# DLRM tower with early table lookups sharing the MLP PSUM banks: semaphore accounting of those banks in the last, peeled block

A Trainium2 kernel in raw Bass, reviewed for correctness before it was run.

## The reference

~~~python
import numpy as np
import jax
import jax.numpy as jnp
def _softmax(x, axis=-1):
    return jax.nn.softmax(x, axis=axis)
def _gelu(x):
    return jax.nn.gelu(x, approximate=True)
def _silu(x):
    return jax.nn.silu(x)
def _sigmoid(x):
    return jax.nn.sigmoid(x)
def _layernorm(x, axis=-1, eps=1e-05):
    m = jnp.mean(x, axis=axis, keepdims=True)
    v = jnp.var(x, axis=axis, keepdims=True)
    return (x - m) / jnp.sqrt(v + eps)
def _scatter_add(tgt, idx, src, axis=0):
    return tgt.at[idx].add(src)
def _segment_sum(src, seg, n):
    return jax.ops.segment_sum(src, seg, n)
kernel_name = 'mk_dlrm_tower_d1_rec_r8_f79c23'
def setup_inputs(seed: int=0):
    np.random.seed(seed)
    _w = jnp.asarray
    def _rec_inputs():
        import jax
        import jax.numpy as jnp
        _tk = jax.random.key(seed)
        ids = jnp.stack([jax.random.randint(jax.random.fold_in(_tk, 200 + f), (2048,), 0, v, jnp.int32) for f, v in enumerate([1000, 12500, 1000, 125000, 1250, 1000, 12500, 12500, 1000, 1250, 1250, 1000, 1000, 1250, 12500, 1000, 12500, 1000, 12500, 12500, 1000, 1000, 1250, 1000, 1250, 1000])], axis=1)
        tbl_0 = 0.05 * jax.random.normal(jax.random.fold_in(_tk, 500 + 0), (1000, 128), jnp.float32)
        tbl_1 = 0.05 * jax.random.normal(jax.random.fold_in(_tk, 500 + 1), (12500, 128), jnp.float32)
        tbl_2 = 0.05 * jax.random.normal(jax.random.fold_in(_tk, 500 + 2), (1000, 128), jnp.float32)
        tbl_3 = 0.05 * jax.random.normal(jax.random.fold_in(_tk, 500 + 3), (125000, 128), jnp.float32)
        tbl_4 = 0.05 * jax.random.normal(jax.random.fold_in(_tk, 500 + 4), (1250, 128), jnp.float32)
        tbl_5 = 0.05 * jax.random.normal(jax.random.fold_in(_tk, 500 + 5), (1000, 128), jnp.float32)
        tbl_6 = 0.05 * jax.random.normal(jax.random.fold_in(_tk, 500 + 6), (12500, 128), jnp.float32)
        tbl_7 = 0.05 * jax.random.normal(jax.random.fold_in(_tk, 500 + 7), (12500, 128), jnp.float32)
        tbl_8 = 0.05 * jax.random.normal(jax.random.fold_in(_tk, 500 + 8), (1000, 128), jnp.float32)
        tbl_9 = 0.05 * jax.random.normal(jax.random.fold_in(_tk, 500 + 9), (1250, 128), jnp.float32)
        tbl_10 = 0.05 * jax.random.normal(jax.random.fold_in(_tk, 500 + 10), (1250, 128), jnp.float32)
        tbl_11 = 0.05 * jax.random.normal(jax.random.fold_in(_tk, 500 + 11), (1000, 128), jnp.float32)
        tbl_12 = 0.05 * jax.random.normal(jax.random.fold_in(_tk, 500 + 12), (1000, 128), jnp.float32)
        tbl_13 = 0.05 * jax.random.normal(jax.random.fold_in(_tk, 500 + 13), (1250, 128), jnp.float32)
        tbl_14 = 0.05 * jax.random.normal(jax.random.fold_in(_tk, 500 + 14), (12500, 128), jnp.float32)
        tbl_15 = 0.05 * jax.random.normal(jax.random.fold_in(_tk, 500 + 15), (1000, 128), jnp.float32)
        tbl_16 = 0.05 * jax.random.normal(jax.random.fold_in(_tk, 500 + 16), (12500, 128), jnp.float32)
        tbl_17 = 0.05 * jax.random.normal(jax.random.fold_in(_tk, 500 + 17), (1000, 128), jnp.float32)
        tbl_18 = 0.05 * jax.random.normal(jax.random.fold_in(_tk, 500 + 18), (12500, 128), jnp.float32)
        tbl_19 = 0.05 * jax.random.normal(jax.random.fold_in(_tk, 500 + 19), (12500, 128), jnp.float32)
        tbl_20 = 0.05 * jax.random.normal(jax.random.fold_in(_tk, 500 + 20), (1000, 128), jnp.float32)
        tbl_21 = 0.05 * jax.random.normal(jax.random.fold_in(_tk, 500 + 21), (1000, 128), jnp.float32)
        tbl_22 = 0.05 * jax.random.normal(jax.random.fold_in(_tk, 500 + 22), (1250, 128), jnp.float32)
        tbl_23 = 0.05 * jax.random.normal(jax.random.fold_in(_tk, 500 + 23), (1000, 128), jnp.float32)
        tbl_24 = 0.05 * jax.random.normal(jax.random.fold_in(_tk, 500 + 24), (1250, 128), jnp.float32)
        tbl_25 = 0.05 * jax.random.normal(jax.random.fold_in(_tk, 500 + 25), (1000, 128), jnp.float32)
        _rk = jax.random.fold_in(_tk, 7)
        r_dense_features = -0.000520686 + 1.00062 * jax.random.normal(jax.random.fold_in(_rk, 101), (2048, 128), jnp.float32)
        W_top1 = 0.0405887 * jax.random.normal(jax.random.fold_in(_tk, 801), (607, 512), jnp.float32)
        W_top2 = 0.0441942 * jax.random.normal(jax.random.fold_in(_tk, 802), (512, 256), jnp.float32)
        W_top3 = 0.0625 * jax.random.normal(jax.random.fold_in(_tk, 803), (256, 1), jnp.float32)
        b_top1 = jnp.zeros((512,), jnp.float32)
        b_top2 = jnp.zeros((256,), jnp.float32)
        return (r_dense_features, ids, tbl_0, tbl_1, tbl_2, tbl_3, tbl_4, tbl_5, tbl_6, tbl_7, tbl_8, tbl_9, tbl_10, tbl_11, tbl_12, tbl_13, tbl_14, tbl_15, tbl_16, tbl_17, tbl_18, tbl_19, tbl_20, tbl_21, tbl_22, tbl_23, tbl_24, tbl_25, W_top1, b_top1, W_top2, b_top2, W_top3)
    r_dense_features, ids, tbl_0, tbl_1, tbl_2, tbl_3, tbl_4, tbl_5, tbl_6, tbl_7, tbl_8, tbl_9, tbl_10, tbl_11, tbl_12, tbl_13, tbl_14, tbl_15, tbl_16, tbl_17, tbl_18, tbl_19, tbl_20, tbl_21, tbl_22, tbl_23, tbl_24, tbl_25, W_top1, b_top1, W_top2, b_top2, W_top3 = _rec_inputs()
    def _L0_rec_setup():
        import jax, jax.numpy as jnp
        import numpy as np
        NUM_SPARSE = 26
        EMBED_DIM = 128
        BATCH = 2048
        key = jax.random.key(seed)
        k1, k2 = jax.random.split(key)
        dense_features = jax.random.normal(k1, (BATCH, EMBED_DIM), dtype=jnp.float32)
        sparse_features = jax.random.normal(k2, (BATCH, NUM_SPARSE, EMBED_DIM), dtype=jnp.float32)
        return {'dense_features': dense_features, 'sparse_features': sparse_features}
    _L0_rec_all = _L0_rec_setup()
    _L0_rec_in = {k: v for k, v in _L0_rec_all.items() if k in ()}
    del _L0_rec_all
    return {'r_dense_features': r_dense_features, 'ids': ids, 'tbl_0': tbl_0, 'tbl_1': tbl_1, 'tbl_2': tbl_2, 'tbl_3': tbl_3, 'tbl_4': tbl_4, 'tbl_5': tbl_5, 'tbl_6': tbl_6, 'tbl_7': tbl_7, 'tbl_8': tbl_8, 'tbl_9': tbl_9, 'tbl_10': tbl_10, 'tbl_11': tbl_11, 'tbl_12': tbl_12, 'tbl_13': tbl_13, 'tbl_14': tbl_14, 'tbl_15': tbl_15, 'tbl_16': tbl_16, 'tbl_17': tbl_17, 'tbl_18': tbl_18, 'tbl_19': tbl_19, 'tbl_20': tbl_20, 'tbl_21': tbl_21, 'tbl_22': tbl_22, 'tbl_23': tbl_23, 'tbl_24': tbl_24, 'tbl_25': tbl_25, 'W_top1': W_top1, 'b_top1': b_top1, 'W_top2': W_top2, 'b_top2': b_top2, 'W_top3': W_top3}
def reference(r_dense_features, ids, tbl_0, tbl_1, tbl_2, tbl_3, tbl_4, tbl_5, tbl_6, tbl_7, tbl_8, tbl_9, tbl_10, tbl_11, tbl_12, tbl_13, tbl_14, tbl_15, tbl_16, tbl_17, tbl_18, tbl_19, tbl_20, tbl_21, tbl_22, tbl_23, tbl_24, tbl_25, W_top1, b_top1, W_top2, b_top2, W_top3):
    import jax
    import jax.numpy as jnp
    def _L0_rec_ref(dense_features, sparse_features):
        import jax, jax.numpy as jnp
        import numpy as np
        NUM_SPARSE = 26
        EMBED_DIM = 128
        BATCH = 2048
        F = NUM_SPARSE + 1
        combined = jnp.concatenate([dense_features[:, None, :], sparse_features], axis=1)
        interactions = jnp.einsum('bfd,bgd->bfg', combined, combined)
        iu, ju = jnp.triu_indices(F, k=1)
        interactions_flat = interactions[:, iu, ju]
        return jnp.concatenate([dense_features, interactions_flat], axis=1)
    e = jnp.stack([tbl_0[ids[:, 0]], tbl_1[ids[:, 1]], tbl_2[ids[:, 2]], tbl_3[ids[:, 3]], tbl_4[ids[:, 4]], tbl_5[ids[:, 5]], tbl_6[ids[:, 6]], tbl_7[ids[:, 7]], tbl_8[ids[:, 8]], tbl_9[ids[:, 9]], tbl_10[ids[:, 10]], tbl_11[ids[:, 11]], tbl_12[ids[:, 12]], tbl_13[ids[:, 13]], tbl_14[ids[:, 14]], tbl_15[ids[:, 15]], tbl_16[ids[:, 16]], tbl_17[ids[:, 17]], tbl_18[ids[:, 18]], tbl_19[ids[:, 19]], tbl_20[ids[:, 20]], tbl_21[ids[:, 21]], tbl_22[ids[:, 22]], tbl_23[ids[:, 23]], tbl_24[ids[:, 24]], tbl_25[ids[:, 25]]], axis=1)
    z = _L0_rec_ref(r_dense_features, e)
    z = z.reshape(z.shape[0], -1)
    h = jnp.concatenate([z, r_dense_features], axis=1)
    h = jnp.maximum(h @ W_top1 + b_top1, 0.0)
    h = jnp.maximum(h @ W_top2 + b_top2, 0.0)
    y = h @ W_top3
    return y
_drawn_inputs = setup_inputs
def setup_inputs(seed=0):
    import zlib
    import numpy as np
    out = dict(_drawn_inputs(seed))
    spreads = {'b_top1': (0.0, 0.1), 'b_top2': (0.0, 0.1)}
    factors = {}
    for name, (base, spread) in spreads.items():
        noise = np.random.default_rng([zlib.crc32(name.encode()), seed]).standard_normal(out[name].shape)
        drawn = base * np.exp(spread * noise) if base else spread * noise
        out[name] = jnp.asarray(drawn.astype(out[name].dtype))
    for name, factor in factors.items():
        out[name] = (out[name] * factor).astype(out[name].dtype)
    return out
~~~

## The kernel before

This version deadlocked:

~~~text
DeadlockException: Deadlock detected!
simulate(): machine quiescent with 13 timeline(s) still parked — deadlock:
  core 0 I-3050: parked on SemWait { wait: SyncWait { sync_type: semaphore, id: 148, ant_name: Some("mlp_copied"), wait_mode: sem_ge_imm, wait_value: Some(35), wait_reg: None }, receive_overhead_ns: 12 }
  core 0 I-3650: parked on SemWait { wait: SyncWait { sync_type: semaphore, id: 147, ant_name: Some("mlp_full"), wait_mode: sem_ge_imm, wait_value: Some(19), wait_reg: None }, receive_overhead_ns: 8 }
  core 0 I-3651: parked on DeviceAcquire { device: Engine { engine: Activation, component: WAIT_STAGE }, role: OTHER, parts: DeviceParts { mask: 65535, mode: 0 } }
  core 0 I-3653: parked on DeviceAcquire { device: Engine { engine: Activation, component: WAIT_STAGE }, role: OTHER, parts: DeviceParts { mask: 65535, mode: 0 } }
  core 0 I-3654: parked on DeviceAcquire { device: Engine { engine: Activation, component: WAIT_STAGE }, role: OTHER, parts: DeviceParts { mask: 65535, mode: 0 } }
  core 0 I-3656: parked on DeviceAcquire { device: Engine { engine: Activation, component: WAIT_STAGE }, role: OTHER, parts: DeviceParts { mask: 65535, mode: 0 } }
  core 0 I-4372: parked on SemWait { wait: SyncWait { sync_type: semaphore, id: 148, ant_name: Some("mlp_copied"), wait_mode: sem_ge_imm, wait_value: Some(37), wait_reg: None }, receive_overhead_ns: 7 }
[cut]
~~~

~~~python
import numpy as np
import concourse.bass as bass
from concourse import mybir
from contextlib import ExitStack
BATCH, DIM, TABLES = 2048, 128, 26
VOCAB = [1000, 12500, 1000, 125000, 1250, 1000, 12500, 12500, 1000, 1250, 1250, 1000, 1000, 1250,
         12500, 1000, 12500, 1000, 12500, 12500, 1000, 1000, 1250, 1000, 1250, 1000]
FEATURES = TABLES + 1
PAIRS = FEATURES * (FEATURES - 1) // 2
HIDDEN1, HIDDEN2 = 512, 256
LOOKUPS = 9
LOOKED_UP = [t for t in range(TABLES) if VOCAB[t] == 1000][:LOOKUPS]
GATHERED = [t for t in range(TABLES) if t not in LOOKED_UP]
ORDER = [0] + [t + 1 for t in GATHERED] + [t + 1 for t in LOOKED_UP]
def pair_rows():
    rows = []
    for r in range(FEATURES):
        for s in range(r + 1, FEATURES):
            a, b = sorted((ORDER[r], ORDER[s]))
            rows.append(DIM + a * FEATURES - a * (a + 1) // 2 + (b - a - 1))
    return rows
def dlrm_tower(nc, dense, ids_gathered, ids_looked_up, tables, w1_dense, w1_pairs, b1, w2, b2, w3,
               out):
    fp32, fp32r, i32 = mybir.dt.float32, mybir.dt.float32r, mybir.dt.int32
    ALU, ACT = mybir.AluOpType, mybir.ActivationFunctionType
    TILE, TILES = 128, 4
    BLOCK = TILE * TILES
    BLOCKS = BATCH // BLOCK
    NG = len(GATHERED)
    ROWED = NG + 1
    EMBED = [list(range(f, min(f + 4, ROWED))) for f in range(0, ROWED, 4)]
    bank_of = {f: e for e, features in enumerate(EMBED) for f in features}
    CHUNKS = 8
    TROWS = 1000 // CHUNKS
    SIDE = FEATURES - 1
    HALF = 16
    GRAMS = TILE // 4 // HALF * TILES
    TURNS = [list(range(r, r + 4)) for r in range(0, 20, 4)] + [[20, 21], [22, 23], [24, 25]]
    KCH = [128, 128, PAIRS - 256, DIM]
    N1, N2 = HIDDEN1 // 128, HIDDEN2 // 128
    ONE_HOTS = 9
    assert LOOKUPS * CHUNKS % ONE_HOTS == 0
    EARLY = 2
    lookups = [("lookup", i, h) for i in range(LOOKUPS) for h in range(2)]
    early, halves = lookups[:2 * EARLY], lookups[2 * EARLY:]
    embeds = [("embed", t, e) for t in range(TILES - 2) for e in range(len(EMBED))]
    own = [[("turn", 0), ("turn", 1)], [("turn", 2), ("turn", 3)], [("turn", 4), ("turn", 5)],
           [("turn", 6), ("turn", 7)], [("z", 3)], [("z", 0), ("z", 1)], [("z", 2)],
           [("layer1", 0, 0)], [("layer1", 0, 1)], [("layer1", 1, 0), ("layer1", 1, 1)],
           [("layer1", 2, 0), ("layer1", 2, 1)], [("layer1", 3, 0), ("layer1", 3, 1)], "E",
           [("layer2", 0)], [("layer2", 1)], "E", [("layer3",)], "E", "E", "E", "E", "E", "E"]
    TAIL = [("place", i) for i in range(EARLY)] + halves[:1]
    spaces = own.count("E")
    for k, steps in enumerate(own):
        if steps == "E":
            n = len(embeds) // spaces
            spaces, steps, embeds = spaces - 1, embeds[:n], embeds[n:]
        TAIL += steps
        upto = round((k + 1) * len(halves) / len(own))
        if "E" in own[k + 1:k + 2]:
            upto += upto % 2
        TAIL += [s for s in halves[:upto] if s not in TAIL]
    assert len(TAIL) == len(set(TAIL))
    BODY = [("gram", 0), ("gram", 1), ("gram", 2)] + [("embed", 2, e) for e in range(len(EMBED))]
    BODY += [("gram", 3), ("gram", 4)] + early + [("embed", 3, e) for e in range(len(EMBED))]
    BODY += [("gram", n) for n in range(5, GRAMS)]
    EMB_USES = [s for s in TAIL + BODY if s[0] == "embed" or (s in halves and s[2] == 1)]
    MIX_USES = [("gram", n) for n in range(GRAMS)] + [s for s in TAIL if s[0] in ("turn", "z", "layer3")]
    MLP_USES = [("place", i) for i in range(EARLY)] + [("layer1", n) for n in range(N1)] + \
        [("layer2", n) for n in range(N2)]
    assert len(MLP_USES) % 2 == 0
    assert len(EMB_USES) % 3 == 0 and len(MIX_USES) % 3 == 0
    def by_act(use):
        return use[0] in ("turn", "layer3")
    ACT_USES = [u for u in MIX_USES if by_act(u)]
    DVE_USES = [u for u in MIX_USES if not by_act(u)]
    first_pair = [r * SIDE - r * (r - 1) // 2 for r in range(SIDE)]
    ctx = ExitStack()
    with ctx:
        def sb(name, shape, dt=fp32):
            return ctx.enter_context(nc.sbuf_tensor(name, shape, dt))
        def sem(name):
            return ctx.enter_context(nc.semaphore(name))
        def banks(name, n):
            return [ctx.enter_context(nc.psum_tensor(f"{name}{i}", [128, 512], fp32)) for i in range(n)]
        emb = sb("emb", [128, BLOCK, FEATURES])
        shared_at = nc.sbuf_base
        shared = sb("shared", [128, 2 * N1 * BLOCK])
        gram = nc.alloc_sbuf_tensor_at("gram", [128, SIDE, 128], fp32, offset=shared_at)
        h1h = nc.alloc_sbuf_tensor_at("h1h", [128, N1, BLOCK], fp32r, offset=shared_at)
        h1l = nc.alloc_sbuf_tensor_at("h1l", [128, N1, BLOCK], fp32r, offset=shared_at + N1 * BLOCK * 4)
        rows = sb("rows", [128, TILES, NG, DIM])
        dense_rows = sb("dense_rows", [128, TILES, DIM])
        gather_ids = sb("gather_ids", [128, TILES, NG], i32)
        pairs = sb("pairs", [128, 4, PAIRS])
        zh = sb("zh", [128, 4, BLOCK], fp32r)
        zl = sb("zl", [128, 4, BLOCK], fp32r)
        w1h = sb("w1h", [128, 4, HIDDEN1], fp32r)
        w1l = sb("w1l", [128, 4, HIDDEN1], fp32r)
        w2h = sb("w2h", [128, N1, HIDDEN2], fp32r)
        w2l = sb("w2l", [128, N1, HIDDEN2], fp32r)
        w3_sb = sb("w3_sb", [128, N2])
        b1_sb = sb("b1_sb", [128, N1])
        b2_sb = sb("b2_sb", [128, N2])
        h1_full = sb("h1_full", [128, 2, BLOCK])
        table = sb("table", [128, 2, CHUNKS * DIM])
        table_h = sb("table_h", [128, 2, CHUNKS * DIM], fp32r)
        table_l = sb("table_l", [128, 2, CHUNKS * DIM], fp32r)
        lookup_ids = sb("lookup_ids", [128, 2, BLOCK], i32)
        one_hot = sb("one_hot", [128, ONE_HOTS, BLOCK], fp32r)
        row_number = sb("row_number", [128, CHUNKS])
        row_number_i = sb("row_number_i", [128, CHUNKS], i32)
        ident = sb("ident", [128, 128])
        y_rows = sb("y_rows", [128, TILE])
        h2 = pairs[:, :, :].rearrange("p j n -> p (j n)")[:, 0:N2 * BLOCK].rearrange("p (c n) -> p c n", c=N2)
        w1_stage = gram[:, 0:20, :].rearrange("p a b -> p (a b)").rearrange("p (c n) -> p c n", n=HIDDEN1)
        w2_stage = h1_full[:, :, :].rearrange("p a b -> p (a b)").rearrange("p (c n) -> p c n", n=HIDDEN2)
        emb_ps = banks("emb_ps", 3)
        mix_ps = banks("mix_ps", 3)
        mlp_ps = banks("mlp_ps", 2)
        weights_in = sem("weights_in")
        w1_sum = sem("w1_sum")
        w_high = sem("w_high")
        w_low = sem("w_low")
        zeroed = sem("zeroed")
        const_ready = sem("const_ready")
        ids_in = [sem(f"ids_in{t}") for t in range(TILES)]
        rows_in = [[sem(f"rows_in{t}_{e}") for e in range(len(EMBED))] for t in range(TILES)]
        gathering = sem("gathering")
        dense_in = sem("dense_in")
        table_in = [sem(f"table_in{s}") for s in range(2)]
        lids_in = [sem(f"lids_in{s}") for s in range(2)]
        table_high = sem("table_high")
        table_low = sem("table_low")
        hot_ready = sem("hot_ready")
        hot_used = sem("hot_used")
        emb_full = sem("emb_full")
        emb_copied = sem("emb_copied")
        mix_zeroed = sem("mix_zeroed")
        mix_full = sem("mix_full")
        mix_copied_act = sem("mix_copied_act")
        mix_copied_dve = sem("mix_copied_dve")
        z_high = sem("z_high")
        mlp_full = sem("mlp_full")
        mlp_copied = sem("mlp_copied")
        h1_low = sem("h1_low")
        y_full = sem("y_full")
        y_out = sem("y_out")
        block = ctx.enter_context(nc.Block())
        def wait(engine, semaphore, count):
            if not (isinstance(count, int) and count <= 0):
                engine.wait_ge(semaphore, count)
        def lookup_no(b, i):
            return b * LOOKUPS + i
        def slot_uses(b, i):
            return b * len(range(i % 2, LOOKUPS, 2)) + i // 2 + 1
        def slot_before(b, i):
            return lookup_no(b, i - 2) if i >= 2 else lookup_no(b - 1, range(i, LOOKUPS, 2)[-1])
        def gathered_in(e):
            return len([f for f in EMBED[e] if f > 0])
        def hot_no(b, i, c):
            return lookup_no(b, i) * CHUNKS + c
        def hot_slot(i, c):
            return (i * CHUNKS + c) % ONE_HOTS
        def emb_no(b, use):
            return b * len(EMB_USES) + EMB_USES.index(use)
        def emb_bank(use):
            return emb_ps[EMB_USES.index(use) % 3]
        def mlp_bank(use):
            return mlp_ps[MLP_USES.index(use) % 2]
        def mlp_no(b, use):
            return (b if use[0] == "place" else b + 1) * len(MLP_USES) + MLP_USES.index(use)
        def mlp_done(b, use):
            return mlp_copied, mlp_no(b, use) + 3
        def mlp_before(b, use):
            return mlp_copied, mlp_no(b, use) + 1
        def mix_no(b, use):
            return b * len(MIX_USES) + MIX_USES.index(use)
        def mix_bank(use):
            return mix_ps[MIX_USES.index(use) % 3]
        def mix_done(b, use):
            if by_act(use):
                return mix_copied_act, (b + 1) * len(ACT_USES) + ACT_USES.index(use) + 1
            return mix_copied_dve, (b + 1) * len(DVE_USES) + DVE_USES.index(use) + 1
        def mix_before(b, use):
            n = MIX_USES.index(use) - 3
            return mix_done(b if n >= 0 else b - 1, MIX_USES[n])
        def run(steps, b, own, ahead):
            for what, *n in steps:
                if what in ahead and (isinstance(b, bass.RuntimeValue) or b < BLOCKS - 1):
                    ahead[what](b + 1, *n)
                if what in own and not (isinstance(b, int) and b < 0):
                    own[what](b, *n)
        def z_columns(ap):
            return ap.rearrange("p (n j) -> p j n", j=4)
        @block.sync
        def _(sp):
            def load_ids(start, t):
                tile_ids = ids_gathered[t * TILE:, :]
                sp.dma_start(gather_ids[:, t, :], tile_ids[bass.ds(start, TILE), :]) \
                    .then_inc(ids_in[t], 16)
            def load_dense(start):
                sp.dma_start(dense_rows[:, :, :],
                             dense[bass.ds(start, BLOCK), :].rearrange("(t p) d -> p t d", p=TILE)) \
                    .then_inc(dense_in, 16)
            def load_lookup(b, start, i):
                wait(sp, table_low, slot_before(b, i) + 1)
                sp.dma_start(table[0:TROWS, i % 2, :],
                             tables[LOOKED_UP[i]].rearrange("(p c) d -> p (c d)", c=CHUNKS)) \
                    .then_inc(table_in[i % 2], 16)
                wait(sp, hot_ready, CHUNKS * (slot_before(b, i) + 1))
                sp.dma_start(lookup_ids[:, i % 2, :],
                             ids_looked_up[i:i + 1, bass.ds(start, BLOCK)].to_broadcast([128, BLOCK])) \
                    .then_inc(lids_in[i % 2], 16)
            load_ids(0, 0)
            load_lookup(0, 0, 0)
            load_ids(0, 1)
            load_lookup(0, 0, 1)
            for t in range(2, TILES):
                load_ids(0, t)
            load_dense(0)
            for i in range(2, 5):
                load_lookup(0, 0, i)
            sp.dma_start(w1_stage[:, 0, :], w1_pairs[0:128, :]).then_inc(weights_in, 16)
            sp.dma_start(w1_stage[:, 1, :], w1_pairs[128:256, :]).then_inc(weights_in, 16)
            sp.wait_ge(w1_sum, 1)
            sp.dma_start(w1_stage[0:KCH[2], 2, :], w1_pairs[256:PAIRS, :]).then_inc(weights_in, 16)
            sp.dma_start(w1_stage[:, 3, :], w1_dense[0:DIM, :]).then_inc(weights_in, 16)
            sp.dma_start(w1_stage[:, 4, :], w1_dense[DIM:2 * DIM, :]).then_inc(weights_in, 16)
            sp.dma_start(w2_stage, w2.rearrange("(c p) n -> p c n", p=128)).then_inc(weights_in, 16)
            sp.dma_start(w3_sb[:, :], w3).then_inc(weights_in, 16)
            sp.dma_start(b1_sb[:, :], b1).then_inc(weights_in, 16)
            sp.dma_start(b2_sb[:, :], b2).then_inc(weights_in, 16)
            for i in range(5, LOOKUPS):
                load_lookup(0, 0, i)
            with sp.Fori(0, BLOCKS - 1) as b:
                start = sp.snap((b + 1) * BLOCK)
                load_lookup(b + 1, start, 0)
                load_lookup(b + 1, start, 1)
                for t in range(TILES):
                    if t == TILES - 1:
                        load_lookup(b + 1, start, 2)
                    sp.wait_ge(emb_full, (b * TILES + t + 1) * len(EMBED))
                    load_ids(start, t)
                for i in range(3, LOOKUPS):
                    load_lookup(b + 1, start, i)
                    if i == 3:
                        sp.wait_ge(mix_full, mix_no(b, ("z", 3)) + 1)
                        load_dense(start)
        @block.gpsimd
        def _(pool):
            pool.memset(ident[:, :], 0.0).then_inc(zeroed, 1)
            pool.iota(row_number_i[:, :], pattern=[[1, CHUNKS]], base=0, channel_multiplier=CHUNKS) \
                .then_inc(zeroed, 1)
            pool.wait_ge(zeroed, 2)
            pool.affine_select(out=ident[:, :], in_=ident[:, :], compare_op=ALU.not_equal, fill=1.0,
                               base=0, pattern=[[-1, 128]], channel_multiplier=1).then_inc(const_ready, 1)
            pool.tensor_copy(row_number[:, :], row_number_i[:, :]).then_inc(const_ready, 1)
            def gather(b, fresh=False):
                for t in range(TILES):
                    pool.wait_ge(ids_in[t], 16 * (b + 1))
                    if not fresh:
                        pool.wait_ge(emb_full, ((b - 1) * TILES + t + 1) * len(EMBED))
                        pool.sem_inc(gathering, 1)
                    for g in range(NG):
                        pool.indirect_dma_start(
                            out=rows[:, t, g, :], out_offset=None, in_=tables[GATHERED[g]],
                            in_offset=bass.IndirectOffsetOnAxis(ap=gather_ids[:, t, g:g + 1], axis=0),
                        ).then_inc(rows_in[t][bank_of[g + 1]], 16)
            gather(0, fresh=True)
            with pool.Fori(1, BLOCKS) as b:
                gather(b)
        @block.tensor
        def _(pe):
            def embed(b, t, e):
                if e == 0:
                    pe.wait_ge(dense_in, 16 * (b + 1))
                pe.wait_ge(rows_in[t][e], 16 * gathered_in(e) * (b + 1))
                wait(pe, emb_copied, emb_no(b, ("embed", t, e)) - 2)
                bank = emb_bank(("embed", t, e))
                for k, f in enumerate(EMBED[e]):
                    src = rows[:, t, f - 1, :] if f > 0 else dense_rows[:, t, :]
                    last = pe.transpose(bank[:, 128 * k:128 * k + 128], src, ident[:, :])
                last.then_inc(emb_full, 1)
            def lookup(b, i, h):
                if i < EARLY:
                    bank = mlp_bank(("place", i))
                else:
                    bank = emb_bank(("lookup", i, 1))
                if h == 0:
                    if i < EARLY:
                        pe.wait_ge(*mlp_before(b, ("place", i)))
                    else:
                        wait(pe, emb_copied, emb_no(b, ("lookup", i, 1)) - 2)
                    pe.wait_ge(table_low, lookup_no(b, i) + 1)
                for c in range(h * CHUNKS // 2, (h + 1) * CHUNKS // 2):
                    pe.wait_ge(hot_ready, hot_no(b, i, c) + 1)
                    hot = one_hot[0:TROWS, hot_slot(i, c), :]
                    cols = slice(DIM * c, DIM * c + DIM)
                    pe.matmul(bank[:, :], table_h[0:TROWS, i % 2, cols], hot,
                              start=(c == 0), stop=False)
                    last = pe.matmul(bank[:, :], table_l[0:TROWS, i % 2, cols], hot,
                                     start=False, stop=(c == CHUNKS - 1))
                    last.then_inc(hot_used, 1)
            def grams(b, n):
                if n % 2 == 0:
                    need = [u for u in EMB_USES if u[0] == "lookup" or u[1] == n // 2]
                    pe.wait_ge(emb_copied, emb_no(b, need[-1]) + 1)
                pe.wait_ge(*mix_before(b, ("gram", n)))
                bank = mix_bank(("gram", n))
                for q in range(HALF):
                    for j in range(4):
                        s = 4 * (n * HALF + q) + j
                        last = pe.matmul(bank[32 * j:32 * j + SIDE, SIDE * q:SIDE * q + SIDE],
                                         emb[:, s, 1:FEATURES], emb[:, s, 0:SIDE], start=True, stop=True)
                last.then_inc(mix_full, 1)
            def turn(b, g):
                if g == 0:
                    pe.wait_ge(*mix_done(b, ("gram", GRAMS - 1)))
                pe.wait_ge(*mix_before(b, ("turn", g)))
                for k, r in enumerate(TURNS[g]):
                    last = pe.transpose(mix_bank(("turn", g))[:, 128 * k:128 * k + 128], gram[:, r, :],
                                        ident[:, :])
                last.then_inc(mix_full, 1)
            def z(b, c):
                if c == 0:
                    pe.wait_ge(*mix_done(b, ("turn", len(TURNS) - 1)))
                pe.wait_ge(*mix_before(b, ("z", c)))
                for j in range(4):
                    src = dense_rows[:, j, :] if c == 3 else pairs[:, j, 128 * c:128 * c + KCH[c]]
                    last = pe.transpose(mix_bank(("z", c))[0:KCH[c], 128 * j:128 * j + 128], src,
                                        ident[:, :])
                last.then_inc(mix_full, 1)
            def layer1(b, n, h):
                if h == 0:
                    pe.wait_ge(*mlp_before(b, ("layer1", n)))
                if n == 0 and h == 0:
                    pe.wait_ge(w_low, 2)
                for c in ((3, 0), (1, 2))[h]:
                    pe.wait_ge(*mix_done(b, ("z", c)))
                    k, cols = KCH[c], slice(128 * n, 128 * n + 128)
                    for w, x in ((w1h, zh), (w1h, zl), (w1l, zh)):
                        last = pe.matmul(mlp_bank(("layer1", n))[:, :], w[0:k, c, cols], x[0:k, c, :],
                                         start=(c == 3 and w is w1h and x is zh), stop=(c == 2 and w is w1l))
                if h == 1:
                    last.then_inc(mlp_full, 1)
            def layer2(b, n):
                pe.wait_ge(*mlp_before(b, ("layer2", n)))
                for c in range(N1):
                    pe.wait_ge(h1_low, b * N1 + c + 1)
                    cols = slice(128 * n, 128 * n + 128)
                    for w, x in ((w2h, h1h), (w2h, h1l), (w2l, h1h)):
                        last = pe.matmul(mlp_bank(("layer2", n))[:, :], w[:, c, cols], x[:, c, :],
                                         start=(c == 0 and w is w2h and x is h1h),
                                         stop=(c == N1 - 1 and w is w2l))
                last.then_inc(mlp_full, 1)
            def layer3(b):
                pe.wait_ge(*mix_before(b, ("layer3",)))
                pe.wait_ge(*mlp_done(b, ("layer2", N2 - 1)))
                for c in range(N2):
                    for t in range(TILES):
                        moving = h2[:, c, :].rearrange("p (j t q) -> p t j q", j=4, t=TILES)[:, t]
                        last = pe.matmul(mix_bank(("layer3",))[32 * t:32 * t + 1, 0:TILE],
                                         w3_sb[:, c:c + 1], moving, start=(c == 0), stop=(c == N2 - 1))
                last.then_inc(mix_full, 1)
            def block_body(b):
                run(BODY, b, {"gram": grams, "embed": embed}, {"lookup": lookup})
                run(TAIL, b, {"turn": turn, "z": z, "layer1": layer1, "layer2": layer2, "layer3": layer3}, ahead)
            ahead = {"lookup": lookup, "embed": embed}
            pe.wait_ge(const_ready, 2)
            run(BODY, -1, {}, {"lookup": lookup})
            run(TAIL, -1, {}, ahead)
            pe.wait_ge(mix_zeroed, 3)
            with pe.Fori(0, BLOCKS - 1) as b:
                block_body(b)
            block_body(BLOCKS - 1)
        @block.scalar
        def _(act):
            def embed(b, t, e):
                act.wait_ge(emb_full, (b * TILES + t) * len(EMBED) + e + 1)
                k = len(EMBED[e])
                act.activation(emb[:, t * TILE:(t + 1) * TILE, EMBED[e][0]:EMBED[e][0] + k],
                               emb_bank(("embed", t, e))[:, 0:128 * k].rearrange("p (k s) -> p s k", k=k),
                               ACT.Copy).then_inc(emb_copied, 1)
            def split_high(b, i):
                act.wait_ge(table_in[i % 2], 16 * slot_uses(b, i))
                wait(act, hot_used, CHUNKS * (slot_before(b, i) + 1))
                act.activation(table_h[0:TROWS, i % 2, :], table[0:TROWS, i % 2, :], ACT.Copy) \
                    .then_inc(table_high, 1)
            def lookup(b, i, h):
                if h == 1:
                    act.wait_ge(hot_used, CHUNKS * (lookup_no(b, i) + 1))
                    act.activation(emb[:, :, ROWED + i], emb_bank(("lookup", i, 1))[:, :], ACT.Copy) \
                        .then_inc(emb_copied, 1)
                elif i + 1 < LOOKUPS:
                    split_high(b, i + 1)
            def place(b, i):
                wait(act, mix_full, mix_no(b - 1, ("gram", GRAMS - 1)) + 1)
                act.wait_ge(hot_used, CHUNKS * (lookup_no(b, i) + 1))
                act.activation(emb[:, :, ROWED + i], mlp_bank(("place", i))[:, :], ACT.Copy) \
                    .then_inc(mlp_copied, 1)
            def turn(b, g):
                act.wait_ge(mix_full, mix_no(b, ("turn", g)) + 1)
                for k, r in enumerate(TURNS[g]):
                    src = mix_bank(("turn", g))[:, 128 * k:128 * k + 128].rearrange("p (j s) -> p j s", j=4)
                    last = act.activation(pairs[:, :, first_pair[r]:first_pair[r] + SIDE - r],
                                          src[:, :, r:SIDE], ACT.Copy)
                last.then_inc(mix_copied_act, 1)
            def z(b, c):
                act.wait_ge(mix_full, mix_no(b, ("z", c)) + 1)
                k = KCH[c]
                src = mix_bank(("z", c))[0:k, :]
                if c == 3:
                    act.activation(zh[0:k, c, :].rearrange("p (j n) -> p j n", j=4), z_columns(src),
                                   ACT.Copy).then_inc(z_high, 1)
                else:
                    act.activation(zh[0:k, c, :], src, ACT.Copy).then_inc(z_high, 1)
            def layer1(b, n, h):
                if h == 1:
                    act.wait_ge(mlp_full, b * (N1 + N2) + n + 1)
                    if n >= 2:
                        act.wait_ge(h1_low, b * N1 + n - 1)
                    act.activation(h1_full[:, n % 2, :], mlp_bank(("layer1", n))[:, :], ACT.Relu,
                                   bias=b1_sb[:, n:n + 1])
                    act.activation(h1h[:, n, :], mlp_bank(("layer1", n))[:, :], ACT.Relu,
                                   bias=b1_sb[:, n:n + 1]).then_inc(mlp_copied, 1)
            def layer2(b, n):
                act.wait_ge(mlp_full, b * (N1 + N2) + N1 + n + 1)
                act.activation(h2[:, n, :], mlp_bank(("layer2", n))[:, :], ACT.Relu,
                               bias=b2_sb[:, n:n + 1]).then_inc(mlp_copied, 1)
            def layer3(b):
                act.wait_ge(mix_full, mix_no(b, ("layer3",)) + 1)
                act.wait_ge(y_out, 16 * (b + 1))
                act.activation(y_rows[:, :].rearrange("o (q j) -> o j q", j=4),
                               mix_bank(("layer3",))[:, 0:TILE].rearrange("o (j q) -> o j q", j=4),
                               ACT.Copy).then_inc(mix_copied_act, 1)
                act.wait_ge(*mix_done(b, ("layer3",)))
                act.dma_start(out[bass.ds(b * BLOCK, BLOCK), :].rearrange("(t s) o -> t (s o)", t=TILES),
                              y_rows[0:128:32, :]).then_inc(y_out, 16)
            def block_body(b):
                if not isinstance(b, int):
                    split_high(b + 1, 0)
                    split_high(b + 1, 1)
                run(BODY, b, {"embed": embed}, {})
                if not isinstance(b, int):
                    split_high(b + 1, EARLY)
                run(TAIL, b, {"turn": turn, "z": z, "layer1": layer1, "layer2": layer2, "layer3": layer3}, ahead)
            ahead = {"place": place, "lookup": lookup, "embed": embed}
            act.sem_inc(mlp_copied, len(MLP_USES))
            act.sem_inc(y_out, 16)
            act.sem_inc(mix_copied_act, len(ACT_USES))
            split_high(0, 0)
            split_high(0, 1)
            split_high(0, EARLY)
            run(TAIL, -1, {}, ahead)
            act.wait_ge(w1_sum, 2)
            act.activation(w1h[:, :, :], w1_stage[:, 0:4, :], ACT.Copy).then_inc(w_high, 1)
            act.activation(w2h[:, :, :], w2_stage, ACT.Copy).then_inc(w_high, 1)
            with act.Fori(0, BLOCKS - 1) as b:
                block_body(b)
            block_body(BLOCKS - 1)
            act.wait_ge(y_out, 16 * (BLOCKS + 1))
        @block.vector
        def _(dve):
            def split_low(b, i):
                dve.wait_ge(table_high, lookup_no(b, i) + 1)
                wait(dve, hot_used, CHUNKS * (slot_before(b, i) + 1))
                dve.tensor_tensor(table_l[0:TROWS, i % 2, :], table[0:TROWS, i % 2, :],
                                  table_h[0:TROWS, i % 2, :].bitcast(fp32), ALU.subtract) \
                    .then_inc(table_low, 1)
            def hots(b, i, h):
                if h == 0:
                    dve.wait_ge(lids_in[i % 2], 16 * slot_uses(b, i))
                for c in range(h * CHUNKS // 2, (h + 1) * CHUNKS // 2):
                    wait(dve, hot_used, hot_no(b, i, c) + 1 - ONE_HOTS)
                    dve.tensor_scalar(one_hot[0:TROWS, hot_slot(i, c), :], lookup_ids[0:TROWS, i % 2, :],
                                      row_number[0:TROWS, c:c + 1], None, ALU.is_equal) \
                        .then_inc(hot_ready, 1)
            def lookup(b, i, h):
                if i + 1 < LOOKUPS:
                    hots(b, i + 1, h)
                if h == 0 and 0 < i < LOOKUPS - 1:
                    split_low(b, i + 1)
            def grams(b, n):
                dve.wait_ge(mix_full, mix_no(b, ("gram", n)) + 1)
                dve.tensor_copy(gram[:, :, HALF * n:HALF * n + HALF].rearrange("p r q -> p q r"),
                                mix_bank(("gram", n))[:, 0:SIDE * HALF].rearrange("p (q r) -> p q r", r=SIDE)) \
                    .then_inc(mix_copied_dve, 1)
            def z(b, c):
                order = [u[1] for u in TAIL if u[0] == "z"]
                dve.wait_ge(z_high, b * len(KCH) + order.index(c) + 1)
                k = KCH[c]
                low, high, src = zl[0:k, c, :], zh[0:k, c, :].bitcast(fp32), mix_bank(("z", c))[0:k, :]
                if c == 3:
                    low, high = (x.rearrange("p (j n) -> p j n", j=4) for x in (low, high))
                    src = z_columns(src)
                dve.tensor_tensor(low, src, high, ALU.subtract).then_inc(mix_copied_dve, 1)
            def layer1(b, n, h):
                if h == 1:
                    dve.wait_ge(*mlp_done(b, ("layer1", n)))
                    dve.tensor_tensor(h1l[:, n, :], h1_full[:, n % 2, :], h1h[:, n, :].bitcast(fp32),
                                      ALU.subtract).then_inc(h1_low, 1)
            def block_body(b):
                for n in range(GRAMS):
                    grams(b, n)
                    if not isinstance(b, int):
                        for step, *m in begin[n]:
                            step(b + 1, *m)
                run(TAIL, b, {"z": z, "layer1": layer1}, {"lookup": lookup})
            begin = [[(split_low, 0), (hots, 0, 0)], [(split_low, 1), (hots, 0, 1)], [], [],
                     [(hots, 1, 0), (hots, 1, 1)], [(hots, 2, 0)], [(split_low, 2)], [(hots, 2, 1)]]
            dve.memset(w1_stage[:, 2, :], 0.0).then_inc(w1_sum, 1)
            for bank in mix_ps:
                dve.memset(bank[:, :], 0.0).then_inc(mix_zeroed, 1)
            dve.sem_inc(mix_copied_dve, len(DVE_USES))
            dve.wait_ge(const_ready, 2)
            for steps in begin:
                for step, *m in steps:
                    step(0, *m)
            run(TAIL, -1, {}, {"lookup": lookup})
            dve.wait_ge(weights_in, 16 * 9)
            dve.tensor_tensor(w1_stage[:, 3, :], w1_stage[:, 3, :], w1_stage[:, 4, :], ALU.add) \
                .then_inc(w1_sum, 1)
            dve.wait_ge(w_high, 2)
            dve.tensor_tensor(w1l[:, :, :], w1_stage[:, 0:4, :], w1h[:, :, :].bitcast(fp32), ALU.subtract) \
                .then_inc(w_low, 1)
            dve.tensor_tensor(w2l[:, :, :], w2_stage, w2h[:, :, :].bitcast(fp32), ALU.subtract) \
                .then_inc(w_low, 1)
            dve.wait_ge(w_low, 2)
            with dve.Fori(0, BLOCKS - 1) as b:
                block_body(b)
            block_body(BLOCKS - 1)
def kernel(**inputs):
    import concourse.bacc as bacc
    from concourse.bass_utils import run_bass_kernel_spmd
    ids = np.asarray(inputs["ids"])
    w1 = np.asarray(inputs["W_top1"])
    arrays = {
        "dense": np.ascontiguousarray(inputs["r_dense_features"]),
        "ids_gathered": np.ascontiguousarray(ids[:, GATHERED]),
        "ids_looked_up": np.ascontiguousarray(ids[:, LOOKED_UP].T),
        "w1_dense": np.ascontiguousarray(np.concatenate([w1[:DIM], w1[DIM + PAIRS:]])),
        "w1_pairs": np.ascontiguousarray(w1[pair_rows()]),
        "b1": np.ascontiguousarray(np.asarray(inputs["b_top1"]).reshape(-1, 128).T),
        "w2": np.ascontiguousarray(inputs["W_top2"]),
        "b2": np.ascontiguousarray(np.asarray(inputs["b_top2"]).reshape(-1, 128).T),
        "w3": np.ascontiguousarray(np.asarray(inputs["W_top3"]).reshape(-1, 128).T),
    }
    for t in range(TABLES):
        arrays[f"table{t}"] = np.ascontiguousarray(inputs[f"tbl_{t}"])
    nc = bacc.Bacc("TRN2", target_bir_lowering=False, num_devices=1)
    ap = {name: nc.dram_tensor(name, a.shape, mybir.dt.from_np(a.dtype), kind="ExternalInput").ap()
          for name, a in arrays.items()}
    out = nc.dram_tensor("y", (BATCH, 1), mybir.dt.float32, kind="ExternalOutput").ap()
    dlrm_tower(nc, ap["dense"], ap["ids_gathered"], ap["ids_looked_up"],
               [ap[f"table{t}"] for t in range(TABLES)], ap["w1_dense"], ap["w1_pairs"],
               ap["b1"], ap["w2"], ap["b2"], ap["w3"], out)
    return run_bass_kernel_spmd(nc, [arrays], core_ids=[0]).results[0]["y"]
~~~

## The change

Two table lookups of the next block are accumulated in the two MLP banks during the Gram phase and placed in `emb` at the start of the tail, so every MLP use carries one running number on `mlp_copied`. The last block has no successor and therefore no `place` steps, while its layer waits are numbered as if they had run. The change has the Activation engine add the two missing counts itself in the peeled block. It does so only after the previous block's last layer-2 copy is known to have finished.

~~~diff
--- before.py
+++ after.py
@@ -443,8 +443,11 @@
                     split_high(b + 1, 1)
                 run(BODY, b, {"embed": embed}, {})
                 if not isinstance(b, int):
                     split_high(b + 1, EARLY)
+                else:
+                    act.wait_ge(*mlp_done(b - 1, ("layer2", N2 - 1)))
+                    act.sem_inc(mlp_copied, EARLY)
                 run(TAIL, b, {"turn": turn, "z": z, "layer1": layer1, "layer2": layer2, "layer3": layer3}, ahead)
             ahead = {"place": place, "lookup": lookup, "embed": embed}
             act.sem_inc(mlp_copied, len(MLP_USES))
             act.sem_inc(y_out, 16)
~~~

## The check

The check is the build for the chip, then a run in the instruction-level simulator with its race detector on. The run must end, and the outputs must be finite and agree with the reference within bounds. The ways it can end:

A. it passes
B. a data race: two accesses to the same memory (SBUF, PSUM or DRAM) that nothing orders, a PSUM bank conflict among them
C. a semaphore race: a wait that different increments can meet, or an increment or clear that is not ordered with a wait and can change what the wait sees
D. deadlock or hang: instructions wait on each other for ever, whether the build finds the cycle, the simulator stops, or the run times out
E. NaN or inf turns up in an output or on the way
F. wrong values: finite, but they differ from the reference by more than the check allows
G. a read of memory that was never written or still holds another tile's data, or an access out of bounds
H. the build refuses the kernel: no space, an operand or instruction that the hardware rules do not allow, or a check of the builder such as low-precision accumulation
I. the chip stops the program with an error

## The review, before the run

**Numbers of the shared MLP banks.** `MLP_USES` holds place 0–1, layer1 0–3 and layer2 0–1, so eight per block. The opening `act.sem_inc(mlp_copied, len(MLP_USES))` gives 8, and the two places of block 0 bring it to 10. Each loop trip adds 2 + 4 + 2 = 8, so after b = 0, 1, 2 the value is 34.

In the peeled block, `layer1(3, 0)` has number 4·8 + 2 = 34 and waits for 35, which is the wait in the deadlock report. Places of block 4 do not exist, so two counts were missing.

**The new lines.** `mlp_done(b - 1, ("layer2", N2 - 1))` with b = 3 is number 3·8 + 7 = 31, plus 3 = 34. The last layer-2 activation of the loop produces that value, earlier in the same engine's program, so the wait ends. `act.sem_inc(mlp_copied, EARLY)` makes 36.

- `layer1(3, 0)` needs 35 and `layer1(3, 1)` needs 36; both are met.
- `layer1(3, 2)` needs 37, which is `layer1(3, 0)` copied. DVE's parked wait is also 37.
- `layer2(3, 0)` needs 39, and `layer3` needs 42 = 36 + 6. All are reached.

The `else` runs only for b = 3, since loop trips carry a runtime value and `block_body` is never called with -1.

**Could the manual increment meet a wait too early?** This is the place that deserves the least trust. PE's `layer3(2)` waits for 34, and a free increment could satisfy it before `h2` is written. The inserted wait for 34 closes that. PE sees 35 only after both layer-2 reads of the banks are finished, so overwriting bank 0 and bank 1 is ordered. The next increment is `layer1(3, 0)`'s copy, which depends on PE having passed 35. All increments of this semaphore come from Activation.

**Early lookups in steady state.**
- PE's early lookup for block b+1 waits for 8(b+1)+1 and +2, the layer-2 copies of block b-1. For b = 0 these are 9 and 10, the places of block 0.
- `place` waits for `hot_used` of the whole lookup and for `mix_full` of the previous block's Gram 7, so `emb` is no longer being read.
- Gram 0 sees the placed columns because it waits for the last lookup's `emb_copied`, which is later in Activation order than `place`.
- `layer1(b, 0)` waits for 8(b+1)+3, which is `place(b+1, 0)` done.

**Other buffers checked.**
- `emb_ps`: 20 embeds and 7 lookups make 27 uses, divisible by three. No embed falls between the two halves of a lookup.
- `mix_ps`: 21 uses. The DVE/ACT counts follow `TAIL` order, and z reads by ACT then DVE are ordered by `z_high`.
- `gram`/`h1h`/`h1l` alias: Activation writes only after `mlp_full`, behind the turns. DVE rewrites `gram` only after the next `mix_full`, behind layer 2.
- `pairs`/`h2` alias: ordered by `mlp_full` and the next turn's `mix_full`.
- `h1_full`: reuse is held by `h1_low` within a block, and across blocks by layer 2's waits.
- `one_hot`: nine slots, 72 chunks per block, reuse held by `hot_used`. Table and id slots wait on `table_low` and `hot_ready`.
- `rows`, `gather_ids` and `dense_rows` wait on `emb_full`, or on `mix_full` of z 3.
- `y_out`: 16 + 4·16 = 80, equal to the final wait.

**Values and initialisation.** Row p·8 + c matches `row_number` and the table layout. The 351 pair offsets, the sample order 4m + j and the output order agree. `mix_ps` is zeroed, so unused partitions are finite. High/low splits keep near-fp32 accuracy. Layer 3's four accumulations sit in different quadrants of one bank, so `start` does not clear a neighbour.

**Residual risk.** The earlier run stopped in the last block, before any final comparison, so a latent race behind that point or a numeric fault would not have shown. None was found.

Chances: A 0.87, B 0.04, C 0.03, D 0.02, E 0.005, F 0.025, G 0.005, H 0.003, I 0.002

Forecast: A

## The result

The version passed the check.

## Why

**The earlier run fixes the fault.** The deadlocked version is the printed code without the new branch. `MLP_USES` has eight entries per block: two `place`, four `layer1`, two `layer2`. The opening `act.sem_inc(mlp_copied, len(MLP_USES))` gives 8, block 0's places give 10, and three loop trips of eight give 34. PE's `layer1(3, 0)` has number 4·8 + 2 = 34, so `mlp_before` asks for 35.

In PE order the wait for 35 precedes the matmuls that raise `mlp_full`. In Activation order the wait for `mlp_full` 3·6 + 0 + 1 = 19 precedes the copy that raises `mlp_copied`. PE therefore waits for Activation, and Activation waits for PE. The dump shows both values, 35 and 19. The third value, 37, is DVE's `mlp_done(3, ("layer1", 0))`, which lies behind both. The missing counts are the two `place` steps of a block 4 that does not exist.

**The repair restores the numbering.** `act.sem_inc(mlp_copied, EARLY)` takes 34 to 36. After that:

- `layer1(3, 0)` and `layer1(3, 1)` ask for 35 and 36, and both are met.
- `layer1(3, 2)` asks for 37, which is the copy of `layer1(3, 0)` out of the same bank.
- `layer2(3, 0)` asks for 39 and `layer2(3, 1)` for 40.
- `layer3(3)` asks for 39 + 3 = 42, and 36 + 6 is 42.

**Position matters.** The increment stands before Activation's `run(TAIL, ...)`. Behind it, Activation would again stop at `mlp_full` 19 first. The branch is taken once, since loop trips carry a runtime `b` and `block_body` gets an integer only for `BLOCKS - 1`.

**No earlier wait is met too soon.** All waits up to 34 belong to uses through `layer2(2, 1)`. The line `act.wait_ge(*mlp_done(b - 1, ("layer2", N2 - 1)))` asks for 34 before the increment. The Trainium skill, "PSUM — Partial Sum Buffer", states that a sequencer instruction follows earlier work being dispatched, not completed, so such a wait orders a hand-made increment behind the copies it counts.

Another path gives the same order here. Activation's `layer3(2)` waits for `mix_full` from PE's `layer3(2)`, which itself waits for 34. Its output DMA then sits behind `act.wait_ge(*mix_done(b, ("layer3",)))`.

**The shared banks in steady state.** The early lookup of block b+1 waits for 8(b+1)+1 and 8(b+1)+2, the last layer-2 copies out of those banks. For b = 0 these are 9 and 10, the places of block 0. `layer1(b, 0)` waits for 8(b+1)+3, the copy made by `place(b+1, 0)`.

**Slips that would break it (not run).**

- Adding 1 instead of 2 stops at 39. DVE's `layer1(3, 3)` waits for 40, PE's `layer2(3, 0)` waits for `h1_low` 16 from that step, and the copy that would make 40 comes behind PE's `layer2(3, 0)`.
- Adding 3 lets `layer1(3, 2)` pass 37 and overwrite bank 0 before `layer1(3, 0)` is copied.
- Putting the two counts into the opening increment makes 14 after the places of block 1. `layer1(0, 2)` can then pass 13 before `layer1(0, 0)` is copied out of bank 0.

**What stays open.** No run has the increment without the new wait, so whether the race detector needs that line is not settled. The pass covers the rest of the kernel as a whole, without singling out any one ordering.

## On a chip

The pass does not show how the chip rounds when Activation's `ACT.Copy` writes an fp32r tile such as `table_h` or `zh`, and the high/low split gets its accuracy from that rounding; this rests on the code alone, since no chip run is shown. Chip timing of the three engines around the shared banks is likewise not run, though the semaphore order read from the code does not depend on timing.

## The review in hindsight

The forecast was right. The step that decided it was counting `mlp_copied` to 34 at the end of the loop, matching 35 to the deadlock report, and then following 36 through 37, 39 and 42 to the end. The deadlock dump gave it a fixed point to check against.

One flaw is real. The review says of PE's `layer3(2)` that "a free increment could satisfy it before `h2` is written. The inserted wait for 34 closes that." It did not look at what Activation passes before it reaches the new branch. In `layer3(2)`, `act.wait_ge(mix_full, mix_no(b, ("layer3",)) + 1)` already needs PE's `layer3(2)` to be finished, and `act.wait_ge(*mix_done(b, ("layer3",)))` stands before the DMA. The count of 34 is therefore reached by that path as well. The conclusion holds, but the protection was credited to the new line alone.

## What to carry to other kernels

When a loop's last trip is peeled and skips steps that raise a running semaphore, count the value at the loop's end against every later wait, and account for each missing increment. A hand-made increment that replaces them needs the exact count, a place ahead of those of the engine's own waits that depend on it, and an order behind the increments that earlier waits on the same semaphore count on. Follow the count to the last wait, on every engine that waits: a count one short can pass the first waits and stop at a later one.
